# A change to a kernel

A Trainium2 kernel in Tile for eight cores. Each change is traced through the code before it is run; then its result is given, and at the end why.

## The inputs

From the reference program:

~~~python
kernel_name = 'mk_decoder_postln_d1_seqx_r8_6c7853'
~~~

The reference program's inputs, by name, type and shape, before any split over the cores:

~~~text
x: bfloat16 [32, 64, 256]
ctx_512: bfloat16 [32, 64, 64]
L0_attn_Wq: bfloat16 [256, 256]
L0_attn_bq: bfloat16 [256]
L0_attn_Wk: bfloat16 [256, 256]
L0_attn_bk: bfloat16 [256]
L0_attn_Wv: bfloat16 [256, 256]
L0_attn_bv: bfloat16 [256]
L0_attn_Wo: bfloat16 [256, 256]
L0_attn_bo: bfloat16 [256]
L0_attn_alibi_slopes: bfloat16 [16]
L0_ffn_gate_w: bfloat16 [64, 256]
L0_ffn_w_gate_up: bfloat16 [64, 352, 256]
L0_ffn_w_down: bfloat16 [64, 256, 176]
L0_ffn_ws_gate_up: bfloat16 [704, 256]
L0_ffn_ws_down: bfloat16 [256, 352]
~~~

## The kernel

This version passes the check below. Parts that the changes do not touch are left out, as marked.

~~~python
import numpy as np
import concourse.bass as bass
from concourse import mybir
from concourse.kernels.custom_comms import mesh
BF = mybir.dt.bfloat16
F16 = mybir.dt.float16
F32 = mybir.dt.float32
ALU = mybir.AluOpType
AF = mybir.ActivationFunctionType
AX = mybir.AxisListType
C = 64
CAP = 64
HC = 48
ORDER = ("a1 b1 k a2 w4 a3 b2 a4 b3 a5 b4 w3 a6 a7 b5 a8 w3 a9 b6 a10 w3 b7 a11 z a12 b8 a13 a14 b9 a15 b10 b11 "
         "a16 b12 w2 b13 a17 b14 b15 a18 w2 b16 a19 b17 s w5 a20 b18 a21 b19 t P b20 b21 R Q S")
W = dict(x=7, w=2, s=3, v=8, k=3)
NEG = -30000.0
def input_shard_spec():
    ax = ("core_a", "core_b", "hbm")
    return {
        "x": (ax, None, None),
        "ctx_512": (ax, None, None),
        "L0_ffn_w_gate_up": (ax, None, None),
        "L0_ffn_w_down": (ax, None, None),
    }
def bc(ap, axis, n):
    u = ap.unsqueeze(axis)
    shape = list(u.shape)
    shape[axis] = n
    return u.broadcast_to(shape)
def np_bf16(a):
    import ml_dtypes
    return np.asarray(a, dtype=np.float32).astype(ml_dtypes.bfloat16)
def kernel(tc, ins, outs):
    nc = tc.nc
    G = [list(range(8))]
    V, S, PL, PE = nc.vector, nc.scalar, nc.gpsimd, nc.tensor
    p = np.arange(128)
    ident_np = np.eye(128)
    tri_np = (p[:, None] < p[None, :]).astype(np.float32)
    causal_np = np.where((p[:, None] % 64) >= np.arange(64)[None, :], 0.0, NEG).astype(np.float16)
    kmask_np = (p[:, None] // 8 % 4 == np.arange(4)[None, :]).astype(np.float32)
    pos = np.tile(np.arange(64), 4)
    posr_np = np.zeros((128, 256))
# ... lines 45 to 49 left out
    words = np.concatenate([
        np_bf16(ident_np).view(np.uint16), np_bf16(tri_np).view(np.uint16), causal_np.view(np.uint16),
        np_bf16(posr_np).view(np.uint16), kmask_np.view(np.uint16).reshape(128, 8)], 1)
    ctab = nc.inline_tensor(np.ascontiguousarray(words).view(ml_dtypes.bfloat16), name="ctab")
    rtab = nc.inline_tensor(np_bf16(aug.reshape(128, 1024)), name="rtab")
    sel_np = (np.arange(64)[:, None, None] % 32 == np.arange(8)[None, :, None]) * np.ones((64, 8, 64))
    stab = nc.inline_tensor(np_bf16(sel_np.reshape(64, 512)), name="stab")
    with tc.sbuf_pool(name="sb", bufs=1) as sb, tc.sbuf_pool(name="wk", bufs=2) as wk, \
            tc.psum_pool(name="ps", bufs=6) as ps, tc.psum_pool(name="pa", bufs=1) as pa:
        def T(shape, dt, name, tag=None):
            return sb.tile(shape, dt, name=name, tag=tag or name)
        def PS(shape, dt, name):
            return ps.tile(shape, dt, name=name, tag="ps")
        def zero(eng, ap):
            eng.memset(ap, 0.0)
# ... lines 65 to 70 left out
        V.memset(dum[:], 0.0)
        def warm(n, out=None):
            if n:
                if out is None:
                    out = PS([128, 512], F32, "wt")[:]
                for _ in range(n):
                    PE.matmul(out, lhsT=wsrc[:, 0:128], rhs=wsrc[:], start=True, stop=True, skip_group_check=True)
        x_tm = T([128, 2, 256], BF, "x_tm")
        nc.scalar.dma_start(out=x_tm[:], in_=xflat.rearrange("(t p) d -> p t d", p=128))
        WT = {n: T([128, 2, 256], BF, n + "T") for n in ("Wq", "Wk", "Wv", "Wo")}
# ... lines 81 to 91 left out
        for i, n in enumerate(("bq", "bk", "bv", "bo")):
            PL.dma_start(out=bia[:, i, :], in_=ins["L0_attn_" + n][:].rearrange("(o c) -> o c", o=1))
        PL.dma_start(out=bia[:, 4, 0:16], in_=ins["L0_attn_alibi_slopes"][:].rearrange("(o h) -> o h", o=1))
        ctx_dup = T([128, 4, 64], BF, "ctx_dup")
        cb2 = ins["ctx_512"][:].rearrange("b s d -> s b d")
        PL.dma_start(out=ctx_dup[0:64], in_=cb2)
        PL.dma_start(out=ctx_dup[64:128], in_=cb2)
        sel = T([64, 8, 64], BF, "sel")
        PL.dma_start(out=sel[:], in_=stab[:, :].rearrange("p (h k) -> p h k", h=8))
# ... lines 101 to 104 left out
        wgT = T([128, 2, 2816], BF, "wgT")
# ... lines 106 to 109 left out
        for m, c0 in enumerate((0, 128, 224)):
            nc.sync.dma_start_transpose(out=wsd[:, m:m + 1, :], in_=ins["L0_ffn_ws_down"][:, c0:c0 + 128])
        wd1 = T([128, 1, 2048], BF, "wd1")
        nc.sync.dma_start_transpose(out=wd1[:], in_=wd_rows[:, 0:128])
        wd2e = T([64, 2048], BF, "wd2e")
        wd2o = T([128, 1, 2048], BF, "wd2o")
        nc.sync.dma_start_transpose(out=wd2o[:], in_=wd_rows[:, 48:176])
        engs = mybir.EngineType
        with tc.manual_schedule(engines={engs.PE, engs.Activation, engs.DVE, engs.Pool}):
# ... lines 119 to 133 left out
            SENT = -3.0e38
# ... lines 135 to 153 left out
            for w, n in enumerate(("Wq", "Wk")):
                for half in range(2):
                    pq = PS([128, 2, 256], F32, "pq")
                    for gg in range(2):
                        g = half * 2 + gg
                        for kt in range(2):
                            PE.matmul(pq[:, gg, :], lhsT=WqP[:, w, kt, g * 128:(g + 1) * 128], rhs=xT[:, kt, :],
                                      start=(kt == 0), stop=False)
                        PE.matmul(pq[:, gg, :], lhsT=augt[:, w, g, :], rhs=posr, start=False, stop=True)
                    if half == 0:
                        V.tensor_copy(qkT[w][:, 0:2, :], pq[:])
                    else:
                        S.copy(qkT[w][:, 2:4, :], pq[:])
            qT, kT = qkT
            Sb = [PS([128, 2, 4, 64], F32, f"S{i}") for i in range(4)]
            th = T([128, 2, 16, 64], F16, "th", tag="A0")
            for t in range(2):
                for g in range(4):
                    for bb in range(2):
                        b = 2 * t + bb
                        for i in range(4):
                            PE.matmul(Sb[i][bb * 64:bb * 64 + 64, t, g, :],
                                      lhsT=qT[32 * i:32 * i + 18, g, b * 64:(b + 1) * 64],
                                      rhs=kT[32 * i:32 * i + 18, g, b * 64:(b + 1) * 64],
                                      start=True, stop=True, skip_group_check=True)
                if t == 0:
                    warm(W["s"])
# ... lines 181 to 183 left out
            for t in range(2):
                for bb in range(2):
                    PL.tensor_copy(ctx_rep[bb * 64:bb * 64 + 64, t],
                                   bc(ctx_dup[bb * 64:bb * 64 + 64, 2 * t + bb, :].rearrange("p (g d) -> p g d", g=8), 2, 4))
            PL.tensor_copy(ctx_bd[0:64, :, :, 0:8], ctx_dup[0:64].rearrange("p b (g d) -> p b g d", g=8))
            PL.tensor_copy(ctx_bd[64:128, :, :, 8:16], ctx_dup[64:128].rearrange("p b (g d) -> p b g d", g=8))
            pv = PS([128, 4, 128], F32, "pv")
            for b in range(4):
                for h2 in range(2):
                    for kt in range(2):
                        PE.matmul(pv[h2 * 64:h2 * 64 + 64, b, :], lhsT=xT[:, kt, b * 64:(b + 1) * 64],
                                  rhs=WT["Wv"][:, kt, :].rearrange("p (m h c) -> p m h c", m=8, h=2)[:, :, h2, :],
                                  start=(kt == 0), stop=False, skip_group_check=True)
                    PE.matmul(pv[h2 * 64:h2 * 64 + 64, b, :], lhsT=posr[:, 0:64],
                              rhs=bvt[:, 0, :].rearrange("p (m h c) -> p m h c", m=8, h=2)[:, :, h2, :],
                              start=False, stop=True, skip_group_check=True)
            pvv = pv[:].rearrange("p b (m c) -> p b m c", m=8)
            pc = PS([128, 2, 2, 128], BF, "pc")
# ... lines 202 to 210 left out
            def make_km():
                for h in range(4):
                    S.activation(km[:, :, :, h].rearrange("p t h c -> p (t h) c"),
                                 ctxT[:].rearrange("p t h c -> p (t h) c"), AF.Identity, scale=cft[:, h:h + 1])
            thm = T([128, 2, 16, 64], F16, "thm", tag="A1")
            mf = T([128, 2, 16, 32], F16, "mf")
            mx = T([128, 2, 16], F16, "mx")
            ths = T([128, 2, 16, 64], F16, "ths", tag="A2")
            Pm = T([128, 2, 16, 64], BF, "Pm", tag="A3")
            oTs = T([128, 2, 256], BF, "oTs")
            x1 = T([128, 2, 256], F32, "x1")
            x1b = T([128, 2, 256], BF, "x1b")
            x1T = T([128, 2, 256], BF, "x1T")
            r2 = T([128, 2, 256], F32, "r2")
            x2 = T([128, 2, 256], F32, "x2")
            x2b = T([128, 2, 256], BF, "x2b")
            x2l = T([128, 2, 256], BF, "x2l")
            x2c = T([128, 2, 256], BF, "x2c")
            x2T = T([128, 2, 256], BF, "x2T")
            t8 = T([128, 2, 8], F32, "t8")
            nm = T([128, 2], F32, "nm")
            ex = T([128, 2, 64], F32, "ex")
            Z = T([128, 2], F32, "Z")
            rep = T([128, 2, 66], F32, "rep")
            mask = T([128, 2, 64], BF, "mask")
            PL.memset(t8[:, :, :], SENT)
            Qs = [T([128, 128, 8], BF, f"Q{t}") for t in range(2)]
            for t in range(2):
                PL.memset(Qs[t][:].rearrange("p (e c) s -> p e c s", e=2)[:, :, HC - HC * t:CAP - HC * t], 0.0)
            iot = T([128, 2, C, 8], BF, "iot")
            PL.iota(iot[:], pattern=[[0, 2], [1, C], [0, 8]], base=1, channel_multiplier=0, allow_small_or_imprecise_dtypes=True)
            def ln_stats(r, nm_, t):
                st = T([128, 6], F32, f"{nm_}st{t}")
                mv = T([128, 2], F32, f"{nm_}mv{t}")
                ve = T([128, 1], F32, f"{nm_}ve{t}")
                rstd = T([128, 1], F32, f"{nm_}rstd{t}")
                V.bn_stats(st[:], r)
                V.bn_aggr(mv[:], st[:])
                V.tensor_scalar(ve[:], mv[:, 1:2], 1e-5, None, op0=ALU.add)
                PL.tensor_tensor(rstd[:], ve[:], mhalf[:, 0:1], op=ALU.pow)
                return mv, rstd
            def ln_center(r, st, out):
                V.tensor_scalar(out, r, st[0][:, 0:1], None, op0=ALU.subtract)
            def ln_bias(st, nm_, t):
                neg = T([128, 1], F32, f"{nm_}neg{t}")
                nb = T([128, 1], F32, f"{nm_}nb{t}")
                PL.tensor_scalar(neg[:], st[0][:, 0:1], -1.0, None, op0=ALU.mult)
                PL.tensor_tensor(nb[:], neg[:], st[1][:], op=ALU.mult)
                return nb
            jes = lambda ap: ap.rearrange("p (s j e) -> p j e s", s=8, j=4)
            rank = T([128, 2, 4, 2, 8], BF, "rank")
            base = T([128, 64], BF, "base")
            ov0 = T([128, 64], BF, "ov0")
            lo = (0, CAP - HC)
            nmxs = [T([128, 4, 32], BF, f"nmx{t}") for t in range(2)]
            for t in range(2):
                zero(PL, nmxs[t][:].rearrange("p i c -> p (i c)").bitcast(F32))
            def chain(t):
                V.tensor_tensor(thm[:, t], th[:, t], bc(cmt, 1, 16), op=ALU.add)
                V.tensor_tensor(mf[:, t], thm[:, t, :, 0:32], thm[:, t, :, 32:64], op=ALU.max)
                V.tensor_tensor(mf[:, t, :, 0:16], mf[:, t, :, 0:16], mf[:, t, :, 16:32], op=ALU.max)
# ... lines 272 to 278 left out
                PT = wk.tile([128, 8, 128], BF, name="PT", tag="PT")
# ... lines 280 to 282 left out
                for m in range(8):
                    for bb in range(2):
                        PE.matmul(po[bb * 64:bb * 64 + 64, m, :], lhsT=PT[:, m, bb * 64:bb * 64 + 64],
                                  rhs=V_bd[:, 2 * t + bb, m, :], start=True, stop=True, skip_group_check=True)
                rs = wk.tile([128, 8, 2], F32, name="rs", tag="rs")
                V.reciprocal(rs[:], po[:, :, 32:34])
                ob = wk.tile([128, 256], BF, name="ob", tag="ob")
                V.tensor_tensor(ob[:].rearrange("p (m h d) -> p m h d", m=8, h=2),
                                po[:, :, 0:32].rearrange("p m (h d) -> p m h d", h=2), bc(rs[:], 3, 16), op=ALU.mult)
                yield
                wo = PS([128, 256], F32, "wo")
                PE.matmul(wo[:], lhsT=ident, rhs=x_tm[:, t], start=True, stop=False)
                PE.matmul(wo[:], lhsT=posr[:, 0:128], rhs=bvt[:, 1, :], start=False, stop=False)
                pot = PS([128, 2, 128], BF, "pot")
                for kt in range(2):
# ... lines 298 to 300 left out
                for kt in range(2):
                    PE.matmul(wo[:], lhsT=oTs[:, kt, t * 128:(t + 1) * 128], rhs=WT["Wo"][:, kt, :],
                              start=False, stop=(kt == 1))
                st = ln_stats(wo[:], "l1", t)
                yield
                ln_center(wo[:], st, x1b[:, t])
                rs1 = T([128, 1], F32, f"rs1{t}")
                PL.tensor_scalar(rs1[:], st[1][:], float(1.0 / np.sqrt(8.0)), None, op0=ALU.mult)
                nb1 = ln_bias(st, "l1", t)
                S.activation(x1[:, t], wo[:], AF.Identity, bias=nb1[:], scale=st[1][:])
# ... lines 311 to 318 left out
                PXT = T([128, 16, 128], BF, f"PXT{t}", tag=f"Y{2 + t}")
                pss = []
                for i in range(4):
                    if t == 0 and i >= 2:
                        pss.append(pa.tile([128, 2, 4, 64], F32, name=f"pss{i}", tag=f"acc{i - 2}"))
# ... lines 324 to 349 left out
                for hf in range(2):
                    if hf == 0:
                        pt = PS([128, 8, 128], BF, "ptx")
                    else:
                        pt = pa.tile([128, 8, 128], BF, name="ptx", tag=f"acc{t}")
# ... lines 355 to 368 left out
                rx = wk.tile([128, 16, 2], F32, name="rx", tag="rx")
                V.reciprocal(rx[:], pox[:, :, 16:18])
                xo = wk.tile([128, 256], F32, name="xo", tag="xo")
# ... lines 372 to 381 left out
                x2cT = wk.tile([128, 2, 128], BF, name="x2cT", tag="x2cT")
# ... lines 383 to 394 left out
                V.match_replace(rep[:, t, :], in_to_replace=t8[:, t, :], in_values=lg[:, t, :], imm_value=3.0e38)
                V.tensor_scalar(mask[:, t], rep[:, t, 0:64], 3.0e38, None, op0=ALU.is_equal)
                prk = PS([128, 64], F32, "prk")
                PE.matmul(prk[:], lhsT=tri, rhs=mask[:, t, :], start=True, stop=(t == 0))
                if t == 1:
                    PE.matmul(prk[:], lhsT=ident, rhs=base[:], start=False, stop=True)
                V.scalar_tensor_tensor(nm[:, t:t + 1], t8r[:, 0:1], -1.0, st[1][:], op0=ALU.mult, op1=ALU.mult)
                S.activation(ex[:, t, :], lg[:, t, 0:64], AF.Exp, bias=nm[:, t:t + 1], scale=st[1][:], accum_out=Z[:, t:t + 1])
                yield
                V.scalar_tensor_tensor(rank[:, t], jes(prk[:]), 1.0, jes(mask[:, t]), op0=ALU.add, op1=ALU.mult)
                if t == 0:
                    pn0 = PS([128, 64], F32, "pn0")
                    PE.matmul(pn0[:], lhsT=onesm[:, :], rhs=mask[:, 0, :], start=True, stop=True)
                    V.tensor_scalar(base[:], pn0[:], float(CAP - HC), float(HC), op0=ALU.max, op1=ALU.min)
                    V.tensor_scalar(ov0[:], pn0[:], float(-HC), 0.0, op0=ALU.add, op1=ALU.max)
                yield
            P = T([128, 2, 4, 2, C, 8], BF, "P")
            def make_p(t, j, rk, c0=None, n=HC):
                c0 = lo[t] if c0 is None else c0
                V.tensor_tensor(P[:, t, j, :, c0:c0 + n], iot[:, :, c0:c0 + n], bc(rk[:, t, j], 2, n), op=ALU.is_equal)
            pgs = {}
            def shared_up(t):
                xp = PS([128, 2, 128], BF, "x2bTp")
                for hh in range(2):
                    PE.transpose(xp[:, hh, :], x2b[:, t, hh * 128:(hh + 1) * 128], ident)
                S.copy(x2T[:, :, t * 128:(t + 1) * 128], xp[:])
                for m, c0 in enumerate((0, 128, 224)):
                    if t == 0:
                        pgs[m] = PS([128, 2, 256], F32, "pgs")
                    for gu in range(2):
                        for hh in range(2):
                            PE.matmul(pgs[m][:, gu, t * 128:(t + 1) * 128], lhsT=wsT[:, hh, gu * 352 + c0:gu * 352 + c0 + 128],
                                      rhs=x2T[:, hh, t * 128:(t + 1) * 128], start=(hh == 0), stop=(hh == 1))
            chains = [chain(0), chain(1)]
            def step(t):
                next(chains[t], None)
            def zeros():
                zero(PL, wd2o[64:80, 0, :].bitcast(F32))
                nc.sync.dma_start(out=wd2e[:], in_=wd2o[64:128, 0, :])
                zero(PL, wsd[0:32, 2, :].bitcast(F32))
            side = {"k": make_km, "z": zeros, "s": lambda: shared_up(0), "t": lambda: shared_up(1),
                    "P": lambda: make_p(0, 0, rank), "Q": lambda: make_p(0, 1, rank), "R": lambda: make_p(1, 0, rank), "S": lambda: make_p(1, 1, rank)}
            for c in ORDER.split():
                if c[0] in "ab":
                    step("ab".index(c[0]))
                elif c[0] == "w":
                    warm(int(c[1:]))
                else:
                    side[c]()
            warm(W["k"])
            for t in range(2):
                for _ in chains[t]:
                    raise AssertionError("chain not finished")
            S.activation(dum[:, 2:3], ex[:, 1, 0:1], AF.Silu)
            em = T([128, 2, 64], F32, "em")
            SS = T([128, 2], F32, "SS")
            den = T([128, 2], F32, "den")
            wgt = T([128, 2, 4, 2, 8], BF, "wgt")
            cnt = T([1, 64], BF, "cnt")
            def count():
                pcn = PS([128, 64], F32, "pcn")
                PE.matmul(pcn[:], lhsT=onesm[:, :], rhs=mask[:, 1, :], start=True, stop=False)
                PE.matmul(pcn[:], lhsT=ident, rhs=base[:], start=False, stop=True)
                V.tensor_scalar(cnt[:], pcn[0:1, :], float(-CAP), 0.0, op0=ALU.add, op1=ALU.max)
                V.tensor_tensor(cnt[:], cnt[:], ov0[0:1, :], op=ALU.add)
            cnts = T([1, 8, 64], BF, "cnts")
            mxc = T([1, 1], F32, "mxc")
            mxi = T([1, 1], mybir.dt.int32, "mxi")
            xsend = [T([128, 8, 2, 128], BF, f"xsend{j}", tag=f"XS{j}") for j in range(4)]
            xrecv = [T([128, 8, 2, 128], BF, f"xrecv{j}", tag=f"A{j}") for j in range(4)]
            ysend = [T([128, 8, 256], BF, f"ysend{j}", tag=f"XS{j}") for j in range(4)]
            yrecv = [T([128, 8, 256], BF, f"yrecv{j}", tag=f"Y{j}") for j in range(4)]
            sact = T([128, 3, 256], BF, "sact")
            QT = T([128, 2, 4, 8, 128], BF, "QT")
            acc = {}
            def send(j, rhs, spare=False, mine=()):
                for hf in range(2):
                    for hh in range(2):
                        if spare and hh == 1:
                            pd = pa.tile([128, 4, 128], F32, name="pd", tag=f"acc{hf}")
                        else:
                            pd = PS([128, 4, 128], F32, "pd")
                        for t in range(2):
                            cols, win = rhs(t, hf)
                            PE.matmul(win(pd[:]), lhsT=x2b[:, t, hh * 128:(hh + 1) * 128], rhs=cols,
                                      start=(t == 0), stop=(t == 1), skip_group_check=True)
                        if (hf, hh) in mine:
                            V.tensor_copy(xsend[j][:, hf * 4:hf * 4 + 4, hh, :], pd[:])
                        else:
                            S.copy(xsend[j][:, hf * 4:hf * 4 + 4, hh, :], pd[:])
                mesh.tile_mesh_alltoall_device(tc, xrecv[j][:].rearrange("p r h c -> p r (h c)"),
                                               xsend[j][:].rearrange("p r h c -> p r (h c)"),
                                               "R p S f -> S p R f", replica_groups=G, stream=f"x{j}")
            def dispatch(j, spare=False, mine=((0, 0),), full=False):
                def rhs(t, hf):
                    c0, n = (0, C) if full else (lo[t], HC)
                    return (P[:, t, j].rearrange("p e c s -> p s e c")[:, hf * 4:hf * 4 + 4, :, c0:c0 + n],
                            lambda pd: pd.rearrange("p s (e c) -> p s e c", e=2)[:, :, :, c0:c0 + n])
                send(j, rhs, spare, mine)
            def shared_act():
                for m in range(3):
                    ssil = wk.tile([128, 256], BF, name="ssil", tag="ob")
                    S.activation(ssil[:], pgs[m][:, 0, :], AF.Silu)
                    V.tensor_tensor(sact[:, m, :], pgs[m][:, 1, :], ssil[:], op=ALU.mult)
            def shared_down():
                for t in range(2):
                    acc[t] = pa.tile([128, 256], F32, name=f"acc{t}", tag=f"acc{t}")
                    for m in range(3):
                        PE.matmul(acc[t][:], lhsT=sact[:, m, t * 128:(t + 1) * 128], rhs=wsd[:, m, :], start=(m == 0), stop=False,
                                  skip_group_check=True)
                    for r in (x2b, x2l):
                        PE.matmul(acc[t][:], lhsT=ident, rhs=r[:, t], start=False, stop=False, skip_group_check=True)
            def make_q(j, c0=None, n=HC):
                for t in range(2):
                    c = lo[t] if c0 is None else c0
                    V.tensor_tensor(Qs[t][:].rearrange("p (e c) s -> p e c s", e=2)[:, :, c:c + n], P[:, t, j, :, c:c + n],
                                    bc(wgt[:, t, j], 2, n), op=ALU.mult)
            def make_qt(j):
                for t in range(2):
                    pq = PS([128, 8, 128], BF, "pqt")
                    for R in range(8):
                        PE.transpose(pq[:, R, :], Qs[t][:, :, R], ident)
                    S.copy(QT[:, t, j], pq[:])
            def combine(t, j, last=False):
                for R in range(8):
                    PE.matmul(acc[t][:], lhsT=QT[:, t, j, R, :], rhs=yrecv[j][:, R, :], start=False,
                              stop=(last and R == 7), skip_group_check=True)
            acts = {j: {} for j in range(4)}
            def glu(gu, tag):
                sg = wk.tile(list(gu[0].shape), BF, name="sg", tag="sg")
                a = wk.tile(list(gu[0].shape), BF, name=tag, tag=tag)
                S.activation(sg[:], gu[0][:], AF.Silu)
                V.tensor_tensor(a[:], gu[1][:], sg[:], op=ALU.mult)
                return a
            def up_rem(j):
                gu = []
                for k in range(2):
                    pg = PS([128, 2, 4, C], F32, f"pr{k}")
                    for hh in range(2):
                        for e2 in range(2):
                            for par in range(2):
                                c0 = (2 * j + e2) * 352 + k * 176 + 112
                                PE.matmul(pg[par * 64:par * 64 + 64, e2], lhsT=wgT[:, hh, c0:c0 + 64],
                                          rhs=xrecv[j][:, par::2, hh, e2 * 64:(e2 + 1) * 64],
                                          start=(hh == 0 and e2 == 0), stop=(hh == 1), skip_group_check=True)
                    gu.append(pg)
                acts[j]["r"] = glu(gu, "a2")
            def up_main(j):
                for e2 in range(2):
                    e = 2 * j + e2
                    gu = []
                    for k in range(2):
                        pg = PS([128, 8, C], F32, f"pg{k}")
                        for hh in range(2):
                            PE.matmul(pg[:], lhsT=wgT[:, hh, e * 352 + k * 176:e * 352 + k * 176 + 128],
                                      rhs=xrecv[j][:, :, hh, e2 * 64:(e2 + 1) * 64], start=(hh == 0), stop=(hh == 1))
                        gu.append(pg)
                    acts[j][e2] = glu(gu, f"a1{e2}")
            def down(j):
                banks = {}
                for hf in range(2):
                    for par in range(2):
                        py = banks[hf, par] = PS([128, 2, 256], F32, "py")
                        for k in range(2):
                            for e2 in range(2):
                                e = 2 * j + e2
                                PE.matmul(py[e2 * 64:e2 * 64 + 64, k, :], lhsT=acts[j][e2][:, 4 * hf + 2 * k + par, :],
                                          rhs=wd1[:, 0, e * 256:(e + 1) * 256], start=(k == 0), stop=False, skip_group_check=True)
                for hf in range(2):
                    for k in range(2):
                        for e2 in range(2):
                            for par in range(2):
                                e = 2 * j + e2
                                w2 = wd2e[:, e * 256:(e + 1) * 256] if par == 0 else wd2o[64:128, 0, e * 256:(e + 1) * 256]
                                PE.matmul(banks[hf, par][e2 * 64:e2 * 64 + 64, k, :],
                                          lhsT=acts[j]["r"][par * 64:par * 64 + 64, e2, 2 * hf + k, :], rhs=w2,
                                          start=False, stop=(k == 1), skip_group_check=True)
                    for par in range(2):
                        dst = ysend[j][:, 4 * hf + par:4 * hf + par + 3:2, :]
                        if par == 0:
                            V.tensor_copy(dst, banks[hf, par][:])
# ... lines 576 to 581 left out
            def finish(t, cc, sems):
                st = ln_stats(acc[t][:], "l3", t)
                xc = wk.tile([128, 256], F32, name="xc", tag="xo")
                ln_center(acc[t][:], st, xc[:])
                V.tensor_scalar(of[:, t], xc[:], st[1][:], None, op0=ALU.mult)
                for p0, n, sem in sems:
                    inc = cc.remote_dma_broadcast_einops(every[t][p0:p0 + n], of[p0:p0 + n, t], remote_sem=sem,
                                                         repeat="R p f -> S p R f")
                    cc.wait_inc(sem, inc, acquire=[every[t][p0:p0 + n]])
                    (nc.sync if p0 == 0 else nc.scalar).dma_start(out=o[t][p0:p0 + n], in_=every[t][p0:p0 + n])
            def output():
                return tc.collective(replica_groups=G, shared_outs=[every[0][:], every[1][:]], sems=3, stream="o")
            for t in range(2):
                PL.tensor_tensor(x2l[:, t], x2[:, t], x2b[:, t], op=ALU.subtract)
            dispatch(0, True)
            make_p(0, 2, rank)
# ... lines 598 to 601 left out
            dispatch(2, True)
            V.tensor_tensor(em[:], ex[:], mask[:], op=ALU.mult)
            V.tensor_reduce(SS[:], em[:], axis=AX.X, op=ALU.add)
            V.scalar_tensor_tensor(den[:], Z[:], 1e-20, SS[:], op0=ALU.mult, op1=ALU.add)
            V.reciprocal(den[:], den[:])
            for t in range(2):
                V.tensor_scalar(wgt[:, t], jes(em[:, t]), den[:, t:t + 1], None, op0=ALU.mult)
            dispatch(3, True, ((0, 0), (1, 0)))
            count()
# ... lines 611 to 634 left out
            make_qt(3)
            with output() as cc:
                for t, sems in ((0, ((0, 128, cc.sems[0]),)), (1, ((0, 64, cc.sems[1]), (64, 64, cc.sems[2])))):
                    for j in range(4):
                        combine(t, j, j == 3)
                    finish(t, cc, sems)
            load = nc.values_load(mxi[0:1, 0:1], min_val=0, max_val=256)
            rank2 = T([128, 2, 4, 2, 8], BF, "rank2")
            left = T([128, 2, 4, 2, 8], BF, "left")
            flat = lambda ap: ap.rearrange("p j e s -> p (j e s)")
            def fresh(n, js):
                for j in js:
                    xsend[j] = T([128, 8, 2, 128], BF, f"xs{n}{j}", tag=f"XS{j}")
                    xrecv[j] = T([128, 8, 2, 128], BF, f"xr{n}{j}", tag=f"A{j}")
            def fresh_y(n, j):
                ysend[j] = T([128, 8, 256], BF, f"ys{n}{j}", tag=f"XS{j}")
                yrecv[j] = T([128, 8, 256], BF, f"yr{n}{j}", tag=f"Y{j}")
            def again():
                with output() as cc:
                    for t in range(2):
                        finish(t, cc, ((0, 128, cc.sems[t]),))
            def compact():
                V.tensor_scalar(flat(left[:, 0]), flat(rank[:, 0]), float(-HC), None, op0=ALU.add)
                V.tensor_scalar(flat(rank2[:, 1]), flat(rank[:, 1]), float(CAP), None, op0=ALU.is_gt)
                V.scalar_tensor_tensor(left[:, 1], rank[:, 1], float(-CAP), jes(ov0[:]), op0=ALU.add, op1=ALU.add)
                V.tensor_tensor(flat(left[:, 1]), flat(left[:, 1]), flat(rank2[:, 1]), op=ALU.mult)
                fresh("c", (0,))
                Pc = [P[:, t, 0].rearrange("p a c s -> p (a c) s").rearrange("p (e c) s -> p e c s", e=8) for t in range(2)]
                view = lambda j: P[:, 0, j].rearrange("p a c s -> p (a c s)")
                az = [view(1 + g).rearrange("p (e r h c) -> p e r h c", e=4, r=8, h=1, c=32) for g in range(2)]
                azr = view(3).rearrange("p (j r c) -> p j r c", j=4, r=8)
                PL.memset(P[:, 0, 1:4].rearrange("p j a c s -> p (j a c s)"), 0.0)
                es = lambda ap: ap.rearrange("p j e s -> p (j e) s")
                for t in range(2):
                    V.tensor_tensor(Pc[t], bc(iot[:, 0, 0:16], 1, 8), bc(es(left[:, t]), 2, 16), op=ALU.is_equal)
                    V.tensor_tensor(Qs[t][:].rearrange("p (e c) s -> p e c s", e=8), Pc[t], bc(es(wgt[:, t]), 2, 16), op=ALU.mult)
                def rhs(t, hf):
                    return (Pc[t].rearrange("p e c s -> p s e c")[:, hf * 4:hf * 4 + 4],
                            lambda pd: pd.rearrange("p s (e c) -> p s e c", e=8))
                send(0, rhs, False, ((0, 0), (1, 1)))
                make_qt(0)
                xe = lambda hh, e: xrecv[0][:, :, hh, e * 16:(e + 1) * 16]
                for g in range(2):
                    gu = []
                    for k in range(2):
                        pg = PS([128, 4, 8, 16], F32, f"pg{k}")
                        for q in range(4):
                            e = 4 * g + q
                            c0 = e * 352 + k * 176
                            for hh in range(2):
                                PE.matmul(pg[:, q], lhsT=wgT[:, hh, c0:c0 + 128], rhs=xe(hh, e), start=(hh == 0), stop=(hh == 1))
                        gu.append(pg)
                    sg = wk.tile([128, 4, 8, 16], BF, name="sg", tag="sg")
                    S.activation(sg[:], gu[0][:], AF.Silu)
                    for e2 in range(2):
                        V.tensor_tensor(az[g][:, e2::2, :, 0, e2 * 16:(e2 + 1) * 16], gu[1][:, e2::2], sg[:, e2::2], op=ALU.mult)
                gu = []
                for k in range(2):
                    pg = PS([128, 4, 8, 16], F32, f"pr{k}")
                    for j in range(4):
                        for hh in range(2):
                            for e2 in range(2):
                                c0 = (2 * j + e2) * 352 + k * 176 + 112
                                PE.matmul(pg[e2 * 64:e2 * 64 + 64, j], lhsT=wgT[:, hh, c0:c0 + 64], rhs=xe(hh, 2 * j + e2),
                                          start=(hh == 0), stop=(hh == 1), skip_group_check=True)
                    gu.append(pg)
                sg = wk.tile([128, 4, 8, 16], BF, name="sg", tag="sg")
                S.activation(sg[:], gu[0][:], AF.Silu)
                for e2 in range(2):
                    r = slice(e2 * 64, e2 * 64 + 64)
                    V.tensor_tensor(azr[r, :, :, e2 * 16:(e2 + 1) * 16], gu[1][r], sg[r], op=ALU.mult)
                fresh_y("c", 0)
                for R2 in range(4):
                    py = PS([128, 2, 256], F32, "py")
                    for k in range(2):
                        R = 2 * R2 + k
                        for e2 in range(2):
                            for j in range(4):
                                e = 2 * j + e2
                                PE.matmul(py[32 * j:32 * j + 32, k], lhsT=az[e // 4][:, e % 4, R, 0, :],
                                          rhs=wd1[:, 0, e * 256:(e + 1) * 256], start=(k == 0 and e2 == 0), stop=False,
                                          tile_position=(0, 32 * j), skip_group_check=True)
                        for e2 in range(2):
                            for j in range(4):
                                e = 2 * j + e2
                                w2 = wd2e[:, e * 256:(e + 1) * 256] if e2 == 0 else wd2o[64:128, 0, e * 256:(e + 1) * 256]
                                PE.matmul(py[32 * j:32 * j + 32, k], lhsT=azr[e2 * 64:e2 * 64 + 64, j, R, :], rhs=w2,
                                          start=False, stop=(k == 1 and e2 == 1),
                                          tile_position=(64 * e2, 32 * j), skip_group_check=True)
                    V.tensor_copy(ysend[0][:, 2 * R2:2 * R2 + 2, :], py[:])
                mesh.tile_mesh_alltoall_device(tc, yrecv[0][:], ysend[0][:], "R p S f -> S p R f", replica_groups=G, stream="y0")
                for t in range(2):
                    combine(t, 0, True)
                again()
            def extra(n):
                V.tensor_scalar(rank2[:].rearrange("p t j e s -> p (t j e s)"), left[:].rearrange("p t j e s -> p (t j e s)"),
                                -float(16 + CAP * n), None, op0=ALU.add)
                fresh(n, range(4))
                for j in range(4):
                    for t in range(2):
                        make_p(t, j, rank2, 0, C)
                    dispatch(j, full=True)
                for j in range(4):
                    make_q(j, 0, C)
                    make_qt(j)
                    up_rem(j)
                    up_main(j)
                    fresh_y(n, j)
                    down(j)
                for t in range(2):
                    for j in range(4):
                        combine(t, j, j == 3)
                again()
                if 16 + (n + 1) * CAP < 256 - CAP:
                    with tc.If(load > 16 + (n + 1) * CAP):
                        extra(n + 1)
            with tc.If(load > 0):
                compact()
                with tc.If(load > 16):
                    extra(0)
~~~

## The check

Each version is built for the chip and then run in the instruction-level simulator with its race detector on. The run must end, and the outputs must be finite and agree with the reference within bounds. A version can fail by a data race, a semaphore race, a deadlock, NaN or inf, wrong values, a read of memory that it has not written, or a refusal by the build. The simulator fills memory that was never written with NaN and refuses most reads of bytes that still belong to an earlier tile. Tile gives a tile its slot at its first write; tiles of one tag take their slots in the order in which the code first writes them, while other ready work may be reordered; a deadlock over slots is found when the kernel is built.

## Change 1, to the kernel above

~~~diff
--- before.py
+++ after.py
@@ -9,8 +9,8 @@
 AF = mybir.ActivationFunctionType
 AX = mybir.AxisListType
 C = 64
-CAP = 64
-HC = 48
+CAP = 32
+HC = 24
 ORDER = ("a1 b1 k a2 w4 a3 b2 a4 b3 a5 b4 w3 a6 a7 b5 a8 w3 a9 b6 a10 w3 b7 a11 z a12 b8 a13 a14 b9 a15 b10 b11 "
          "a16 b12 w2 b13 a17 b14 b15 a18 w2 b16 a19 b17 s w5 a20 b18 a21 b19 t P b20 b21 R Q S")
 W = dict(x=7, w=2, s=3, v=8, k=3)
@@ -236,7 +236,7 @@
             PL.memset(t8[:, :, :], SENT)
             Qs = [T([128, 128, 8], BF, f"Q{t}") for t in range(2)]
             for t in range(2):
-                PL.memset(Qs[t][:].rearrange("p (e c) s -> p e c s", e=2)[:, :, HC - HC * t:CAP - HC * t], 0.0)
+                PL.memset(Qs[t][:], 0.0)
             iot = T([128, 2, C, 8], BF, "iot")
             PL.iota(iot[:], pattern=[[0, 2], [1, C], [0, 8]], base=1, channel_multiplier=0, allow_small_or_imprecise_dtypes=True)
             def ln_stats(r, nm_, t):
@@ -467,6 +467,7 @@
             sact = T([128, 3, 256], BF, "sact")
             QT = T([128, 2, 4, 8, 128], BF, "QT")
             acc = {}
+            n_full = lambda r: getattr(r, "part", False)
             def send(j, rhs, spare=False, mine=()):
                 for hf in range(2):
                     for hh in range(2):
@@ -478,6 +479,7 @@
                             cols, win = rhs(t, hf)
                             PE.matmul(win(pd[:]), lhsT=x2b[:, t, hh * 128:(hh + 1) * 128], rhs=cols,
                                       start=(t == 0), stop=(t == 1), skip_group_check=True)
+                        if n_full(rhs): V.memset(pd[:].rearrange("p s (e c) -> p s e c", e=2)[:, :, :, CAP:], 0.0)
                         if (hf, hh) in mine:
                             V.tensor_copy(xsend[j][:, hf * 4:hf * 4 + 4, hh, :], pd[:])
                         else:
@@ -490,6 +492,7 @@
                     c0, n = (0, C) if full else (lo[t], HC)
                     return (P[:, t, j].rearrange("p e c s -> p s e c")[:, hf * 4:hf * 4 + 4, :, c0:c0 + n],
                             lambda pd: pd.rearrange("p s (e c) -> p s e c", e=2)[:, :, :, c0:c0 + n])
+                rhs.part = not full
                 send(j, rhs, spare, mine)
             def shared_act():
                 for m in range(3):
@@ -728,7 +731,7 @@
                 again()
             def extra(n):
                 V.tensor_scalar(rank2[:].rearrange("p t j e s -> p (t j e s)"), left[:].rearrange("p t j e s -> p (t j e s)"),
-                                -float(16 + CAP * n), None, op0=ALU.add)
+                                -float(16 + C * n), None, op0=ALU.add)
                 fresh(n, range(4))
                 for j in range(4):
                     for t in range(2):
@@ -745,8 +748,8 @@
                     for j in range(4):
                         combine(t, j, j == 3)
                 again()
-                if 16 + (n + 1) * CAP < 256 - CAP:
-                    with tc.If(load > 16 + (n + 1) * CAP):
+                if 16 + (n + 1) * C < 256 - CAP:
+                    with tc.If(load > 16 + (n + 1) * C):
                         extra(n + 1)
             with tc.If(load > 0):
                 compact()
~~~

### Trace

1. The diff, hunk by hunk.
 - `CAP` goes 64→32 and `HC` 48→24. This touches `lo`, `base`, `ov0`, `cnt`, the default window of `make_p` and `make_q`, `left`, and the recursion bound.
 - The memset of `Qs[t]` now covers the whole [128,128,8] tile.
 - `n_full` is a new Python lambda that reads a function attribute.
 - `send` gains a `V.memset` on `pd` (tag "ps" or "acc0"/"acc1"), columns `CAP:` of each expert half.
 - `dispatch` sets `rhs.part = not full`.
 - `extra` subtracts `16 + C*n`, and its bound uses C.

2. Windows. `lo = (0, CAP - HC)` is (0, 8). `make_p` writes columns 0:24 for t=0 and 8:32 for t=1. `V.tensor_scalar(base[:], pn0[:], float(CAP - HC), float(HC), op0=ALU.max, op1=ALU.min)` clamps n0 to 8..24, so ranks of t=1 start at 9 at the lowest, and iota 9..32 in columns 8:32 matches all up to 32. With n0=3, base is 8 and slots 4..8 stay empty. With n0=40, slots 1..24 hold t=0 and ov0 is 16. No slot is shared.

3. Does `send` read PSUM columns nobody wrote? For hf=0, hh=0, the t=0 matmul with `start=True` clears the bank's bits and writes columns 0:24 of each e. The t=1 matmul without start adds on 8:24 and overwrites 24:32, where the bits are clear; the Trainium skill's PSUM page gives that rule. Columns 32:64 get `V.memset(...[:, :, :, CAP:], 0.0)`. The union is 0:64, so both `V.tensor_copy` and `S.copy` read written bytes.

4. Is the memset legal? `pd` is F32 in PSUM and VectorE writes 4-byte dtypes there. The view is [128,4,2,32], with the partition in dim 0. The same-tile dependences order it after the matmuls and before the copy, and put the bank's engines in turn. VectorE leaves the bits alone, and the next user starts with `start=True`.

5. Does `n_full` choose correctly? `rhs.part` is set before `send` is called. With `full=True` it is False and window 0:64 is written. The `rhs` in `compact` has no attribute, so it takes the default False; its eight windows of 16 fill all 128 columns. The flag is right in all three cases.

6. `Qs`. `make_q` fills columns 0:24 or 8:32 of each e, while `make_qt` transposes `Qs[t][:, :, R]`, all 128 columns. The rest now comes from the full memset. For j=1..3 the same windows are rewritten and the zeros persist. `P` outside its windows is read by neither `dispatch` nor `make_q`.

7. What runs now? `mask` selects from 64 experts with six entries of `t8r` per token, so 256 tokens give a mean of 256*6/64 = 24 per expert. Some expert must therefore be at 24 or more, and a spread that takes one past 32 gives `load > 0`. `compact` likely runs, and `extra(0)` runs when an excess is over 16. The exchange behind `mxi` is left out.

8. `compact` arithmetic. `left[0] = rank - 24`, giving 1..ov0 for the overflow; unmasked entries give -24. `left[1] = (rank - 32 + ov0) * (rank > 32)` begins at ov0+1. With n0=40, n1=20: ov0=16, ranks of t=1 run 25..44, and those over 32 map to 17..28. `cnt` is 24+20-32 = 12, plus 16, which is 28. The counts agree. `Pc` compares with iota 1..16 and fills all of `P[:, t, 0]`.

9. `extra(n)` with C. n=0 subtracts 16 and covers left 17..80; n=1 covers 81..144; n=2 covers 145..208; n=3 covers 209..272. `make_p(t, j, rank2, 0, C)` uses 64 slots, so a step of C is correct, where a step of CAP would have counted tokens twice. The largest left is 256-32 = 224 (n0=n1=128: 104+120). Bound: 16+192 = 208 < 224 builds `extra(3)`; 272 < 224 stops. bf16 integers reach -24-208 = -232, which is exact.

10. Does the extra level `extra(3)` need new space? `fresh(3, ...)` reuses tags XS and A, and `fresh_y` reuses XS and Y; names `xs30` and so on are new, streams are the same. No new tag appears. The order xs, then ys, in each XSj slot matches levels 0..2. Whether streams consume a resource per call is not visible.

11. Does the accumulation survive? `combine` uses `start=False` on `acc[t]`, whose bits stay set after the first groups. `compact` passes `spare=False` and `extra` leaves it False, so tags acc0 and acc1 are not retaken. The reissued `finish` reads the larger sum, and `again` opens a new `output()` collective guarded by `shared_outs`.

12. A concern in the newly executed `compact`: `py[32 * j:32 * j + 32, k]` is written with `tile_position=(64 * e2, 32 * j)` for e2=0 and then e2=1, two row tiles into one bank. The Trainium skill's PSUM page says different row tiles may not access one bank at the same time, and in-kernel `down` separates them as `banks[hf, par]`. Between (e2=0, j=0) and (e2=1, j=0) lie three matmuls on other column tiles, but those are e2=0 j=1..3, which can overlap. (e2=0, j=3) is directly followed by (e2=1, j=0), in another quadrant of that bank. No wait separates them. So a collision is possible on the chip by that rule; whether the simulator's detector models overlap between TensorE matmuls, which start and complete in program order, is not shown.

13. Zero padding for `compact`: `PL.memset(P[:, 0, 1:4]...)` precedes the `az` and `azr` writes, and every 32-column lhsT is then fully written. `ysend[0]` row 32j+16*e2+c equals column e*16+c, which matches `Qs` viewed with e=8. Placement is consistent.

14. Weighing. Steps 2 to 6 show every byte covered on the main path, and 8, 9, 11 and 13 show the overflow arithmetic complete. The riskiest new access is the read of `pd` columns 32:64, closed by the added memset. The remaining doubt is the row-tile pair of step 12 in code that rarely ran before, which would appear as a bank conflict. The forecast is a pass.

Verdict before the run: it passes the check (chance of passing: 68 in 100).

### Result

The version failed with a data race.

~~~text
concourse.bass_interp.WorkerRaceCondition: Worker process crashed during simulation: 1 (exit code 1), 2 (exit code 1), 3 (exit code 1), 4 (exit code 1), 5 (exit code 1), 6 (exit code 1), 7 (exit code 1), 8 (exit code 1)
Worker 1 raised bass_rust.PsumBankConflict: PSUM bank conflict (core 0): PE WRITE(py_1767) and the earlier PE WRITE(py_1767) both use PSUM bank 1, partitions 0-31, and nothing orders them: the earlier instruction is PE instruction #1804 and engine PE is only synchronized with PE instructions through #1786. PSUM collision: two Tensor Engine matmuls from different row tiles (stationary operands at SBUF partitions 0 and 64, tiling mode 64x32) write the same PSUM bank quadrant (partitions 0-31 and 0-31) without ordering. The PE array runs different row tiles of one tiling mode concurrently; on trn [cut]
Prior Instruction I-1776 :  PE Matmult out=[dt.float32@py_1767_set:[[512, 32], [1, 256]]] in=[dt.bfloat16@wd2e_149_set:[[2048, 64], [1, 256]], dt.bfloat16@P_399_set+3072:[[8192, 64], [1, 32]]] start_tensor_calc=False stop_tensor_calc=False tile_size=(64, 32) tile_position=(0, 0) ldweights=False  layer=timed_kernel
Current Instruction I-1780 :  PE Matmult out=[dt.float32@py_1767_set:[[512, 32], [1, 256]]] in=[dt.bfloat16@wd2o_150_set+131328:[[2048, 64], [1, 256]], dt.bfloat16@P_399_set+527360:[[8192, 64], [1, 32]]] start_tensor_calc=False stop_tensor_calc=False tile_size=(64, 32) tile_position=(64, 0) ldweights=False  layer=timed_kernel
Prior Instruction Traceback:
File "kernel.py", line 755, in kernel
compact()
File "kernel.py", line 724, in compact
PE.matmul(py[32 * j:32 * j + 32, k], lhsT=azr[e2 * 64:e2 * 64 + 64, j, R, :], rhs=w2,
~~~

## Trying a fix

Step 12 found it: #1804 (`wd2e`, `tile_position` (0, 0)) and the current write (`wd2o`, (64, 0)) put row tiles 0 and 64 on `py_1767`, bank 1, partitions 0-31. The message's end is cut. One full-row matmul per `j`, over stacked weights, removes the pair without a second bank.

~~~diff
--- before.py
+++ after.py
@@ -707,4 +707,6 @@
                     r = slice(e2 * 64, e2 * 64 + 64)
                     V.tensor_tensor(azr[r, :, :, e2 * 16:(e2 + 1) * 16], gu[1][r], sg[r], op=ALU.mult)
+                V.tensor_copy(wd2o[0:64, 0, :].rearrange("p (j e f) -> p j e f", j=4, e=2)[:, :, 1],
+                              wd2e[:].rearrange("p (j e f) -> p j e f", j=4, e=2)[:, :, 0])
                 fresh_y("c", 0)
                 for R2 in range(4):
@@ -718,11 +720,9 @@
                                           rhs=wd1[:, 0, e * 256:(e + 1) * 256], start=(k == 0 and e2 == 0), stop=False,
                                           tile_position=(0, 32 * j), skip_group_check=True)
-                        for e2 in range(2):
-                            for j in range(4):
-                                e = 2 * j + e2
-                                w2 = wd2e[:, e * 256:(e + 1) * 256] if e2 == 0 else wd2o[64:128, 0, e * 256:(e + 1) * 256]
-                                PE.matmul(py[32 * j:32 * j + 32, k], lhsT=azr[e2 * 64:e2 * 64 + 64, j, R, :], rhs=w2,
-                                          start=False, stop=(k == 1 and e2 == 1),
-                                          tile_position=(64 * e2, 32 * j), skip_group_check=True)
+                        for j in range(4):
+                            PE.matmul(py[32 * j:32 * j + 32, k], lhsT=azr[:, j, R, :],
+                                      rhs=wd2o[:, 0, (2 * j + 1) * 256:(2 * j + 2) * 256],
+                                      start=False, stop=(k == 1),
+                                      tile_position=(0, 32 * j), skip_group_check=True)
                     V.tensor_copy(ysend[0][:, 2 * R2:2 * R2 + 2, :], py[:])
                 mesh.tile_mesh_alltoall_device(tc, yrecv[0][:], ysend[0][:], "R p S f -> S p R f", replica_groups=G, stream="y0")
~~~

Every write to `py` now spans all 128 rows, so no two row tiles meet in its bank. The upper half of `wd2o` is overwritten only in odd expert blocks; printed code reads only partitions 64 to 127, which stay intact. `azr` holds zeros in the other expert's columns, so one product gives both sums. No tile is added. The doubt is a fault further on in `compact` or `extra`, which the crash hid. Chance of passing: 77 in 100.

The patched version passed the check.

The run reported no PSUM bank conflict and no race, and the outputs agree; the patched version was not run on a chip. The patch cures the fault and keeps all of change 1. It puts one 128-row matmul in place of each pair of 64-row matmuls and adds one `V.tensor_copy`. The "upper half" of `wd2o` in the forecast means partitions 0 to 63. The sentence that printed code reads only partitions 64 to 127 holds for the code before the patch, since the new matmuls read all 128. Whether a left-out line reads partitions 0 to 63 cannot be seen here. In the forecast, "Every write to `py` now spans all 128 rows" holds for `compact` only: `down` still uses 64-row tiles, in separate banks.

## Why change 1 failed

The deciding rule is on the Trainium skill's PSUM page: TensorE writes from different row tiles of one tiling mode may not meet in one bank quadrant, and software must order them. Before the change, likely no expert overflowed at `CAP` 64, so `with tc.If(load > 0):` skipped these lines. A chip would be harmed too: the page measured error 1004 for such writes at four or more fp32 columns, and these have 256.

The trace in hindsight. Step 12 found the exact site, then dropped it: "whether the simulator's detector models overlap between TensorE matmuls, which start and complete in program order, is not shown", and step 14 called the read of `pd` the riskiest new access and forecast a pass. In-order start and completion was allowed to weigh against a rule quoted four sentences earlier, though the PSUM page names two TensorE writes from different row tiles of one tiling mode as a collision. Step 7 had already taken `compact` as likely to run, so steps 7 and 12 together pointed to the data race.

Step 13's "row 32j+16*e2+c equals column e*16+c" is right, since e=2j+e2. The patched version relies on the same placement.

To carry over. When a change of capacity makes a rarely taken `tc.If` arm run, check that arm as new code; there as elsewhere, two matmuls from different row tiles of one tiling mode, here with stationary operands at SBUF partitions 0 and 64, must not write one PSUM bank quadrant unless something beyond queue order keeps them apart.
